# A change to a kernel

A Trainium2 kernel in raw Bass. Each change is traced through the code before it is run; then its result is given, and at the end why.

## The inputs

From the reference program:

~~~python
kernel_name = 'mk_decoder_postln_d1_seqx_r4_3a9f37'
~~~

The reference program's inputs, by name, type and shape:

~~~text
x: float32 [4, 512, 512]
ctx_2048: float32 [4, 512, 512]
L0_attn_Wq: float32 [512, 512]
L0_attn_Wkv_down: float32 [512, 128]
L0_attn_Wk_up: float32 [128, 512]
L0_attn_Wv_up: float32 [128, 512]
L0_xattn_W_qkv: float32 [1536, 512]
L0_xattn_W_o: float32 [512, 512]
L0_xattn_beta_q: float32 []
L0_xattn_beta_k: float32 []
L0_xattn_gate: float32 []
L0_xattn_log_tau: float32 []
L0_ffn_Wg: float32 [8, 512, 512]
L0_ffn_Wu: float32 [8, 512, 512]
L0_ffn_Wd: float32 [8, 512, 512]
L0_ffn_Ga: float32 [2, 512, 64]
L0_ffn_Gb: float32 [2, 64, 512]
L0_ffn_Ua: float32 [2, 512, 64]
L0_ffn_Ub: float32 [2, 64, 512]
L0_ffn_Da: float32 [2, 512, 64]
L0_ffn_Db: float32 [2, 64, 512]
L0_ffn_Wr: float32 [512, 8]
L0_ffn_temperature: float32 [1]
~~~

## The kernel

This version passes the check below. Parts that the changes do not touch are left out, as marked.

~~~python
import math
from contextlib import ExitStack
import numpy as np
import concourse.bass as bass
from concourse import mybir
from concourse.alu_op_type import AluOpType as ALU
ACT = mybir.ActivationFunctionType
AX = mybir.AxisListType.X
F32 = mybir.dt.float32
F16 = mybir.dt.float16
BF16 = mybir.dt.bfloat16
P = 128
B, S, D = 4, 512, 512
H, HD, NOPE = 16, 32, 8
ROPE = HD - NOPE
LAT = 128
E, F, R = 8, 512, 64
NL = 2
TOPK = 54
TT = S // P
DT = D // P
FT = F // P
N = B * S
NT = N // P
EPS = 1e-5
NEG = -1.0e30
SX = 16.0
SW = 64.0
SQ = 4.0
SV = 16.0
SP = 1024.0
SM = 64.0
SNM = 64.0
G = 4
# ... lines 35 to 37 left out
for _t in range(TT):
# ... lines 39 to 47 left out
        A_SEQ += [("pv", _h - 1)]
A_SEQ += [("pv", H - 1)]
# ... lines 50 to 65 stand in the diff
        C_SEQ += [(x, _c, f) for f in range(FT) for x in ("g", "u")]
    if _c:
        C_SEQ += [("d", _c - 1, t) for t in range(TT)]
C_AT = {u: n for n, u in enumerate(C_SEQ)}
# ... lines 70 to 74 left out
class Chain:
    def __init__(self, eng, sem, base=0):
        self.eng, self.sem, self.base, self.n = eng, sem, base, 0
    def link(self, ins, wait=None):
        self.n += 1
        ins.then_inc(self.sem, 1)
        (wait or self.eng.wait_ge)(self.sem, self.base + self.n)
def decoder(nc, a):
    ctx = ExitStack()
    def sem(name):
        return ctx.enter_context(nc.semaphore(name))
    def sb(stack, name, shape, dt=F32):
        return stack.enter_context(nc.sbuf_tensor(name, shape, dt))
    with ctx:
        banks = ctx.enter_context(nc.psum_tensor("banks", [P, 8, 512], F32))
        max_ps = banks[:, 0:3, :].rearrange("p b n -> p (b n)")
        st_ps = banks[:, 3:6, :].rearrange("p b n -> p (b n)")
        resid = sb(ctx, "resid", [P, NT, D])
        identf = sb(ctx, "identf", [P, P])
        ident16 = sb(ctx, "ident16", [P, P], F16)
        identb = sb(ctx, "identb", [P, P], BF16)
        eps = sb(ctx, "eps", [P, 1])
        negc = sb(ctx, "negc", [P, 1])
        stats = sb(ctx, "stats", [P, TT, 6])
        mv = sb(ctx, "mv", [P, TT, 2])
        lnv = sb(ctx, "lnv", [P, TT])
        rstd = sb(ctx, "rstd", [P, TT])
        nwt = sb(ctx, "nwt", [P, TT])
        coef = sb(ctx, "coef", [P, 8])
        wr_raw = sb(ctx, "wr_raw", [P, DT, E])
        wr16 = sb(ctx, "wr16", [P, DT, 2 * E], F16)
# ... lines 106 to 109 left out
        xT = sb(sa, "xT", [P, 2, DT, S], F16)
        cT = sb(sa, "cT", [P, 2, S], F16)
# ... lines 112 to 138 left out
        raw_ku = raw_osb[:, 512:1024]
        raw_vu = raw_osb[:, 1024:1536]
# ... lines 141 to 159 stand in the diff
        tm = sb(ca, "tm", [P, 512])
        ex = sb(ca, "ex", [P, 2, 512])
        attf = sb(ca, "attf", [P, 2, 512])
        attT = sb(ca, "attT", [P, 2, 2, 4, P], F16)
        ca.close()
        w16 = sb(ctx, "w16", [P, 2, 3, 2, 4, 512], F16)
# ... lines 166 to 175 stand in the diff
        w_loaded = sem("w_loaded")
        consts = sem("consts")
# ... lines 178 to 207 left out
        ctx_loaded = sem("ctx_loaded")
        bw_hi = sem("bw_hi")
        bw_lo = sem("bw_lo")
# ... lines 211 to 219 stand in the diff
        b_step = sem("b_step")
        b_var = sem("b_var")
        b_ln = sem("b_ln")
        b_rstd = sem("b_rstd")
        x2_written = sem("x2_written")
        x1_fetched = sem("x1_fetched")
        x2_kept = sem("x2_kept")
        stage_loaded = [sem(f"stage{m}_loaded") for m in range(3)]
        lora_loaded = sem("lora_loaded")
        la_turned = sem("la_turned")
# ... lines 230 to 235 stand in the diff
        wr_step = sem("wr_step")
        logits_ready = sem("logits_ready")
# ... lines 238 to 257 left out
        def wait_a_free(eng, b, u):
            n = A_AT[u]
            eng.wait_ge(a_drained[n % 2], b * A_PER[n % 2] + n // 2)
        def a_bank(u):
# ... lines 262 to 278 stand in the diff
            eng.wait_ge(c_ready, e * C_N + (C_AT[u] + 1))
        def wait_c_free(eng, e, u):
            n = C_AT[u]
            eng.wait_ge(c_drained[n % 8], e * (C_N // 8) + n // 8)
# ... lines 283 to 286 left out
        WN = ["Wg", "Wu", "Wd"]
        block = ctx.enter_context(nc.Block())
        @block.sync
        def _(sp):
# ... lines 291 to 310 left out
            sp.dma_start(raw_o[:, :, :], a["W_o"].rearrange("(t p) n -> p t n", p=P)).then_inc(b_loaded, 16)
            def load_x1(b):
                sp.dma_start(x1row[:, :, :], resid[:, bass.ds(b * TT, TT), :]).then_inc(x1_fetched, 16)
            def load_context(b):
# ... lines 315 to 328 stand in the diff
                    if n:
# ... lines 330 to 339 stand in the diff
                    sp.dma_start(stage[:, m], a[WN[m]][e + 1].rearrange("(t p) n -> p t n", p=P)).then_inc(stage_loaded[m], 16)
            y = a["y"].rearrange("(c t p) d -> c p t d", p=P, t=TT)
            for c in range(B):
                sp.wait_ge(y_ready, c + 1)
                sp.dma_start(y[c], resid[:, c * TT:(c + 1) * TT, :]).then_inc(y_stored, 16)
# ... lines 345 to 350 stand in the diff
            pool.memset(mask_kq[:, :], 0.0).then_inc(consts, 1)
            pool.memset(sel[:, :, :], 0.0).then_inc(consts, 1)
            pool.memset(eps[:, :], EPS).then_inc(consts, 1)
# ... lines 354 to 367 left out
            with pool.Fori(0, B) as b:
                for u in range(2 * TT):
# ... lines 370 to 380 left out
                    nc.gpsimd.tensor_tensor(rows[:, u % 2, :, half:HD], turn_b[:, :, :, 1], turn_b[:, :, :, 0],
                                            ALU.add).then_inc(roped, 1)
                for h in range(H):
# ... lines 384 to 389 stand in the diff
                    c, f = n // FT, n % FT
                    nc.gpsimd.tensor_tensor(mid16[:, c % 2, 1, f, :], midf[:, n % 2, :], mid16[:, c % 2, 0, f, :],
                                            ALU.subtract).then_inc(mid_lo, 1)
        @block.tensor
        def _(pe):
            def three(out, l, r, n, done=None):
                for i in range(n):
                    for j, (x, y) in enumerate(((0, 0), (0, 1), (1, 0))):
                        mm = nc.tensor.matmul(out, l(x, i), r(y, i), start=(i == 0 and j == 0),
                                              stop=(i == n - 1 and j == 2))
                if done is not None:
                    mm.then_inc(done, 1)
                return mm
# ... lines 403 to 504 left out
            for d in range(DT):
                if d:
                    pe.wait_ge(wo_drained, d)
                for t in range(4):
                    mm = nc.tensor.transpose(banks[:, 0, t * P:(t + 1) * P], raw_o[:, t, d * P:(d + 1) * P], identf[:, :])
# ... lines 510 to 604 stand in the diff
                    cs = slice(c * 512, (c + 1) * 512)
                    for f in range(FT):
                        for m, name in enumerate("gu"):
# ... lines 608 to 631 left out
        def _(act):
            def scaled(out, in_, scale):
                return nc.scalar.activation(out, in_, ACT.Copy, scale=scale)
# ... lines 635 to 641 left out
            with act.Fori(0, B) as b:
# ... lines 643 to 674 left out
                def exps(h):
# ... lines 676 to 682 left out
                    nc.scalar.activation(pf[:, h % 2, :], st_ps[:, 0:TRI], ACT.Exp,
                                         scale=1.0 / (SQ * SQ * math.sqrt(HD))).then_inc(exp_done, 1)
# ... lines 685 to 701 left out
                nc.scalar.activation(lnv[:, :], mv[:, :, 1], ACT.Ln, bias=eps[:, 0:1]).then_inc(ln_done, 1)
                act.wait_ge(ln_done, b + 1)
                nc.scalar.activation(rstd[:, :], lnv[:, :], ACT.Exp, scale=-0.5).then_inc(rstd_ready, 1)
# ... lines 705 to 710 stand in the diff
            for d in range(DT):
# ... lines 712 to 771 stand in the diff
            act.wait_ge(r_act, 2)
            nc.scalar.activation(rt[:, 4], rt[:, 3], ACT.Abs, bias=negc[:, 0:1]).then_inc(r_act, 1)
# ... lines 774 to 796 stand in the diff
                for c in range(B):
# ... lines 798 to 820 left out
        def _(dve):
            ts_, tt_, stt = nc.vector.tensor_scalar, nc.vector.tensor_tensor, nc.vector.scalar_tensor_tensor
            def low(out, src, hi, scale):
                return stt(out=out, in0=src, scalar=scale, in1=hi, op0=ALU.mult, op1=ALU.subtract)
# ... lines 825 to 833 left out
            def wait_apart(signal, value):
                dve.wait_ge(signal, value)
                dve.sem_inc(passed, 1)
            def refine(chain, n0, n1):
                y, t, v = rstd[:, n0:n1], nwt[:, n0:n1], mv[:, n0:n1, 1]
                chain.link(tt_(t, y, y, ALU.mult))
                chain.link(stt(out=t, in0=v, scalar=EPS, in1=t, op0=ALU.add, op1=ALU.mult))
                chain.link(ts_(t, t, -0.5, 1.5, ALU.mult, ALU.add))
                chain.link(tt_(y, y, t, ALU.mult))
            with dve.Fori(0, B) as b:
                def split(u, out, hi, scale, view=lambda x: x):
                    dve.wait_ge(a_hi, b * len(A_HI) + (A_HI.index(u) + 1))
                    low(out, view(a_bank(u)), hi, scale).then_inc(a_drained[a_slot(u)], 1)
# ... lines 847 to 921 left out
                for t in range(TT):
                    row = resid[:, b * TT + t, :]
# ... lines 924 to 929 left out
            chain.link(ts_(coef[:, 6:7], coef[:, 4:5], -1.0, 1.0, ALU.mult, ALU.add))
            chain.link(tt_(coef[:, 6:7], coef[:, 6:7], coef[:, 2:3], ALU.mult))
            chain.link(stt(out=coef[:, 6:7], in0=coef[:, 4:5], scalar=coef[:, 1:2], in1=coef[:, 6:7], op0=ALU.mult, op1=ALU.add))
# ... lines 933 to 938 stand in the diff
                wqw[:, 0].rearrange("p t n -> p (t n)"), SW).then_inc(bw_lo, 1)
# ... lines 940 to 1022 stand in the diff
            tt3 = rt[:, 2]
            dve_tmp = rt[:, 7]
            tt_(dve_tmp, rt[:, 0], rt[:, 1], ALU.add).then_inc(wr_step, 1)
# ... lines 1026 to 1041 left out
            for pick in range(2):
# ... lines 1043 to 1046 left out
                for sh in (1, 2, 4):
                    chain.link(tt_(dst[:, :, sh:E], src[:, :, sh:E], src[:, :, 0:E - sh], ALU.add))
                    chain.link(nc.vector.tensor_copy(dst[:, :, 0:sh], src[:, :, 0:sh]))
                    src, dst = dst, src
# ... lines 1051 to 1063 left out
            chain.link(tt_(w, w, msk, ALU.add))
            chain.link(nc.vector.tensor_reduce(wsum, w, AX, ALU.add))
            chain.link(ts_(wsum, wsum, 1e-8, None, ALU.max))
# ... lines 1067 to 1092 stand in the diff
                def hidden(c):
                    for f in range(FT):
# ... lines 1095 to 1105 left out
                def add(c):
                    for t in range(TT):
                        u = ("d", c, t)
                        wait_c_filled(dve, e, u)
                        row = resid[:, c * TT + t, :]
                        stt(out=row, in0=c_bank(u), scalar=wt[:, c * TT + t, bass.ds(e, 1)], in1=row,
                            op0=ALU.mult, op1=ALU.add).then_inc(c_drained[C_AT[u] % 8], 1)
                for c in range(B + 1):
                    if c < B:
# ... lines 1115 to 1120 stand in the diff
                    for m in range(3):
                        low_w((pair * 2 + par) + 2, par, m)
            for par in range(2):
                expert(E - 2 + par, par)
            chain = Chain(dve, f_step)
            for c in range(B):
                for t in range(TT):
                    wait_c_drained(dve, E - 1, ("d", c, t))
                    row = resid[:, c * TT + t, :]
# ... lines 1130 to 1137 left out
                for t in range(TT):
                    row = resid[:, c * TT + t, :]
                    ins = ts_(row, row, mv[:, t, 0:1], rstd[:, t:t + 1], ALU.subtract, ALU.mult)
                    if t < TT - 1:
                        chain.link(ins)
# ... lines 1143 to 1153 stand in the diff
    emb = np.arange(S, dtype=np.float32)[:, None] * freqs[None, :].astype(np.float32)
    c, s = np.cos(emb), np.sin(emb)
    both = np.stack([np.stack([c, s], -1), np.stack([s, c], -1)])
# ... lines 1157 to 1180 left out
~~~

## The check

Each version is built for the chip and then run in the instruction-level simulator with its race detector on. The run must end, and the outputs must be finite and agree with the reference within bounds. A version can fail by a data race, a semaphore race, a deadlock, NaN or inf, wrong values, a read of memory that it has not written, or a refusal by the build. The simulator fills memory that was never written with NaN and refuses most reads of bytes that still belong to an earlier tile.

## Change 1, to the kernel above

~~~diff
--- before.py
+++ after.py
@@ -50,16 +50,29 @@
 A_AT = {u: n for n, u in enumerate(A_SEQ)}
 A_N = len(A_SEQ)
 A_PER = [(A_N + 1) // 2, A_N // 2]
-B_SEQ = [("cT", d) for d in range(DT)] + [("A", d) for d in range(DT)] + [("CW", n) for n in range(4)]
-B_SEQ += [("xT", 0), ("xT", 1), ("sc", 0), ("xT", 2), ("sc", 1), ("xT", 3), ("sc", 2), ("sc", 3)]
-for _t in range(TT):
-    B_SEQ += [("aT", _t), ("out", _t)]
-    if _t:
-        B_SEQ += [("x2", _t - 1)]
-B_SEQ += [("x2", TT - 1)]
-B_AT = {u: n for n, u in enumerate(B_SEQ)}
-B_N = len(B_SEQ)
-assert B_N % 8 == 0
+B_BODY = [("aT", 0), ("cT", 0), ("cT", 1), ("out", 0), ("cT", 2), ("cT", 3), ("top", 1), ("norm", 0),
+          ("A", 0), ("A", 1), ("A", 2), ("aT", 1), ("out", 1), ("A", 3), ("xT", 0), ("xT", 1), ("top", 2), ("norm", 1),
+          ("sc", 0), ("aT", 2), ("out", 2), ("top", 3), ("norm", 2), ("xT", 2), ("sc", 1), ("aT", 3), ("out", 3),
+          ("sc", 2), ("xT", 3), ("norm", 3), ("first", 0), ("sc", 3), ("CW", 0), ("CW", 1), ("ln", 0), ("CW", 2), ("CW", 3),
+          ("x2", 0), ("x2", 1), ("x2", 2), ("x2", 3)]
+B_FIRST = [(k, t) for k in ("cT", "A") for t in range(4)]
+B_FIRST += [("xT", 0), ("xT", 1), ("sc", 0), ("xT", 2), ("sc", 1), ("xT", 3), ("sc", 2), ("sc", 3), ("first", 0)]
+B_FIRST += [("CW", t) for t in range(4)]
+B_LAST = [("aT", 0), ("out", 0), ("lr", 0), ("top", 1), ("norm", 0), ("aT", 1), ("out", 1), ("lr", 1), ("top", 2),
+          ("norm", 1), ("aT", 2), ("out", 2), ("lr", 2), ("top", 3), ("norm", 2), ("aT", 3), ("out", 3), ("lr", 3), ("norm", 3),
+          ("lr", 4), ("ln", 0), ("x2", 0), ("x2", 1), ("x2", 2), ("x2", 3), ("lr", 5)]
+B_BANK = {"aT": (0, 1, 0, 1), "out": (2, 3, 2, 3), "x2": (0, 1, 2, 3), "cT": (4, 5, 6, 7), "A": (4, 5, 6, 7),
+          "CW": (4, 5, 6, 7), "xT": (4, 5, 4, 5), "sc": (6, 7, 6, 7)}
+B_NEXT = ("cT", "A", "CW", "xT", "sc")
+def bank_before(seq, n, earlier):
+    at = lambda u: B_BANK[u[0]][u[1]] if u[0] in B_BANK else None
+    for m in range(n - 1, -1, -1):
+        if at(seq[m]) == at(seq[n]):
+            return seq[m], False
+    for u in reversed(earlier):
+        if at(u) == at(seq[n]):
+            return u, True
+    return None, False
 C_SEQ = []
 for _c in range(B + 1):
     if _c < B:
@@ -141,19 +154,23 @@
         sa.close()
         x2T = sb(ctx, "x2T", [P, 2, DT, N], F16)
         stage = sb(ctx, "stage", [P, 3, 4, 512])
+        la_raw = sb(ctx, "la_raw", [P, 4, R])
+        lb_raw = sb(ctx, "lb_raw", [R, 512])
+        laT = sb(ctx, "laT", [R, 2, 512], F16)
+        lb16 = sb(ctx, "lb16", [R, 2, 512], F16)
+        fold = sb(ctx, "fold", [P, 2, 512])
         ca = ctx.enter_context(ExitStack())
         c_raw = sb(ca, "c_raw", [P, 4, D])
         cxT = sb(ca, "cxT", [P, 2, DT, 512], F16)
         wqw = sb(ca, "wqw", [P, 2, 4, D], F16)
         woT = sb(ca, "woT", [P, 2, DT, D], F16)
-        raw_q = sb(ca, "raw_q", [P, 4, D])
-        raw_o = sb(ca, "raw_o", [P, 4, D])
         kq = sb(ca, "kq", [P, 2, DT, 512], F16)
         cw = sb(ca, "cw", [P, 2, 4, D], F16)
         x1row = sb(ca, "x1row", [P, TT, D])
         x2row = sb(ca, "x2row", [P, TT, D])
         x1T = sb(ca, "x1T", [P, 2, 2, DT, P], F16)
         tsc = sb(ca, "tsc", [P, 4, 512])
+        raw_q, raw_o = x2row, tsc
         wk = sb(ca, "wk", [P, 2, 512])
         top8 = sb(ca, "top8", [P, 7, 8])
         small = sb(ca, "small", [P, 2, 4])
@@ -166,10 +183,6 @@
         mid16 = sb(ctx, "mid16", [P, 2, 2, FT, 512], F16)
         sil = sb(ctx, "sil", [P, 2, 512])
         midf = sb(ctx, "midf", [P, 2, 512])
-        la_raw = sb(ctx, "la_raw", [P, 4, R])
-        lb_raw = sb(ctx, "lb_raw", [R, 512])
-        laT = sb(ctx, "laT", [R, 2, 512], F16)
-        lb16 = sb(ctx, "lb16", [R, 2, 512], F16)
         rt = sb(ctx, "rt", [P, 14, NT, E])
         rs1 = sb(ctx, "rs1", [P, 8, NT])
         wt = sb(ctx, "wt", [P, NT, E])
@@ -211,9 +224,9 @@
         wo_ready = sem("wo_ready")
         wo_hi = sem("wo_hi")
         wo_drained = sem("wo_drained")
-        b_ready = sem("b_ready")
-        b_hi = sem("b_hi")
-        b_drained = [sem(f"b_bank{k}_drained") for k in range(8)]
+        b_ready = {k: sem(f"b_{k}_ready") for k in B_BANK}
+        b_hi = {k: sem(f"b_{k}_hi") for k in B_BANK}
+        b_drained = {k: sem(f"b_{k}_drained") for k in B_BANK}
         top_step = sem("top_step")
         ex_ready = sem("ex_ready")
         att_ready = sem("att_ready")
@@ -230,6 +243,7 @@
         lora_hi = sem("lora_hi")
         lora_lo = sem("lora_lo")
         lora_mm = sem("lora_mm")
+        lora_out = sem("lora_out")
         lora_added = sem("lora_added")
         e_hi = sem("e_hi")
         e_lo = sem("e_lo")
@@ -262,17 +276,11 @@
             return banks[:, 6 + a_slot(u), :]
         A_HI = [("xT", d) for d in range(DT)] + [("c",)] + [("v", t) for t in range(TT)]
         def b_bank(u):
-            return banks[:, B_AT[u] % 8, :]
-        def wait_b_filled(eng, b, u):
-            eng.wait_ge(b_ready, b * B_N + (B_AT[u] + 1))
-        def wait_b_drained(eng, b, u):
-            n = B_AT[u]
-            eng.wait_ge(b_drained[n % 8], b * (B_N // 8) + (n // 8 + 1))
-        def wait_b_free(eng, b, u):
-            n = B_AT[u]
-            eng.wait_ge(b_drained[n % 8], b * (B_N // 8) + n // 8)
-        B_SPLIT = [u for u in B_SEQ if u[0] not in ("sc", "out")]
-        B_HI = {u: n for n, u in enumerate(B_SPLIT)}
+            return banks[:, B_BANK[u[0]][u[1]], :]
+        def count(b, u):
+            return b * 4 + (u[1] + 1)
+        def upto(b, u):
+            return b * 4 + (u[1] + 1 + FREE)
         def c_bank(u):
             return banks[:, C_AT[u] % 8, :]
         def wait_c_filled(eng, e, u):
@@ -315,14 +323,13 @@
                 sp.dma_start(c_raw[:, :, :], a["ctx"][b].rearrange("(t p) d -> p t d", p=P)).then_inc(ctx_loaded, 16)
             load_context(0)
             load_x1(0)
-            with sp.Fori(0, B - 1) as b:
-                wait_b_filled(sp, b, ("cT", DT - 1))
-                load_context(b + 1)
-                sp.wait_ge(b_var, b * TT + TT)
-                load_x1(b + 1)
             for m in range(3):
                 sp.dma_start(stage[:, m], a[WN[m]][0].rearrange("(t p) n -> p t n", p=P)).then_inc(stage_loaded[m], 16)
-            sp.wait_ge(x2_kept, 16 * B)
+            with sp.Fori(0, B - 1) as b:
+                sp.wait_ge(b_ready["cT"], upto(b, ("cT", 3)))
+                load_context(b + 1)
+                sp.wait_ge(b_ready["xT"], upto(b, ("xT", 3)))
+                load_x1(b + 1)
             for e in range(NL):
                 for m in range(3):
                     n = 3 * e + m
@@ -330,10 +337,9 @@
                         sp.wait_ge(lora_lo, 2 * n)
                     sp.dma_start(la_raw[:, :, :], a[LORA[m][0]][e].rearrange("(t p) r -> p t r", p=P)).then_inc(lora_loaded, 16)
                     sp.dma_start(lb_raw[:, :], a[LORA[m][1]][e]).then_inc(lora_loaded, 16)
-                if e == 0:
-                    for m in range(3):
-                        sp.wait_ge(e_lo, m + 1)
-                        sp.dma_start(stage[:, m], a[WN[m]][1].rearrange("(t p) n -> p t n", p=P)).then_inc(stage_loaded[m], 16)
+                    if 1 <= n <= 3:
+                        sp.wait_ge(e_lo, n)
+                        sp.dma_start(stage[:, n - 1], a[WN[n - 1]][1].rearrange("(t p) n -> p t n", p=P)).then_inc(stage_loaded[n - 1], 16)
             with sp.Fori(1, E - 1) as e:
                 for m in range(3):
                     sp.wait_ge(e_lo, e * 3 + (m + 1))
@@ -345,6 +351,8 @@
             sp.wait_ge(y_stored, 16 * B)
         @block.gpsimd
         def _(pool):
+            for s in [att_ready, x2_kept] + [d[k] for d in (b_ready, b_drained) for k in B_BANK]:
+                pool.sem_inc(s, FREE)
             for t in (identf, ident16, identb):
                 pool.memset(t[:, :], 0.0).then_inc(consts, 1)
             pool.memset(mask_qk[:, :], 0.0).then_inc(consts, 1)
@@ -384,6 +392,12 @@
                     pool.wait_ge(p_hi, b * H + (h + 1))
                     nc.gpsimd.tensor_tensor(plo[:, h % 2, 0:POOL_COLS], pf[:, h % 2, 0:POOL_COLS],
                                             phi[:, h % 2, 0:POOL_COLS], ALU.subtract).then_inc(p_lo_pool, 1)
+            for n in range(2 * 3 * TT):
+                m, t = n // TT % 3, n % TT
+                if t == 0:
+                    pool.wait_ge(stage_loaded[m], 16 * (n // (3 * TT) + 1))
+                pool.wait_ge(lora_out, n + 1)
+                nc.gpsimd.tensor_tensor(stage[:, m, t, :], stage[:, m, t, :], fold[:, n % 2, :], ALU.add).then_inc(lora_added, 1)
             with pool.Fori(0, E) as e:
                 for n in range(B * FT):
                     pool.wait_ge(mid_hi, e * (B * FT) + (n + 1))
@@ -510,95 +524,84 @@
                 mm.then_inc(wo_ready, 1)
             pe.wait_ge(wo_drained, DT)
             pe.wait_ge(bw_lo, 1)
-            with pe.Fori(0, B) as b:
-                pe.wait_ge(ctx_loaded, b * 16 + 16)
-                for d in range(DT):
-                    u = ("cT", d)
-                    wait_b_free(pe, b, u)
-                    for t in range(4):
-                        mm = nc.tensor.transpose(b_bank(u)[:, t * P:(t + 1) * P], c_raw[:, t, d * P:(d + 1) * P], identf[:, :])
-                    mm.then_inc(b_ready, 1)
-                for d in range(DT):
-                    wait_b_drained(pe, b, ("cT", d))
-                for d in range(DT):
-                    wait_b_free(pe, b, ("A", d))
-                    three(b_bank(("A", d)), lambda x, i: wqw[:, x, i, d * P:(d + 1) * P], lambda y, i: cxT[:, y, i, :], 4, b_ready)
+            def low_rank(n):
+                pe.wait_ge(lora_loaded, 32 * (n + 1))
+                if n:
+                    pe.wait_ge(lora_lo, 2 * n)
                 for t in range(4):
-                    wait_b_free(pe, b, ("CW", t))
-                    three(b_bank(("CW", t)), lambda x, i: cxT[:, x, i, t * P:(t + 1) * P], lambda y, i: woT[:, y, i, :], 4, b_ready)
-                def turn_x(t, name, src):
-                    u = (name, t)
-                    wait_b_free(pe, b, u)
-                    for d in range(DT):
-                        mm = nc.tensor.transpose(b_bank(u)[:, d * P:(d + 1) * P], src(d), identf[:, :])
-                    mm.then_inc(b_ready, 1)
-                def scores(t):
-                    u = ("sc", t)
-                    wait_b_drained(pe, b, ("xT", t))
-                    if t == 0:
-                        for d in range(DT):
-                            wait_b_drained(pe, b, ("A", d))
-                    wait_b_free(pe, b, u)
-                    three(b_bank(u), lambda x, i: x1T[:, t % 2, x, i, :], lambda y, i: kq[:, y, i, :], DT, b_ready)
-                def weighted(t):
-                    pe.wait_ge(att_ready, b * TT + (t + 1))
-                    turn_x(t, "aT", lambda n: attf[:, t % 2, n * P:(n + 1) * P])
-                    wait_b_drained(pe, b, ("aT", t))
-                    if t == 0:
-                        for n in range(4):
-                            wait_b_drained(pe, b, ("CW", n))
-                    u = ("out", t)
-                    wait_b_free(pe, b, u)
-                    three(b_bank(u), lambda x, i: attT[:, t % 2, x, i, :], lambda y, i: cw[:, y, i, :], 4, b_ready)
-                def turn_x2(t):
-                    pe.wait_ge(x2_written, b * TT + (t + 1))
-                    turn_x(t, "x2", lambda d: x2row[:, t, d * P:(d + 1) * P])
-                def turn_x1(t):
-                    turn_x(t, "xT", lambda d: x1row[:, t, d * P:(d + 1) * P])
-                pe.wait_ge(x1_fetched, b * 16 + 16)
-                turn_x1(0)
-                turn_x1(1)
-                scores(0)
-                turn_x1(2)
-                scores(1)
-                turn_x1(3)
-                scores(2)
-                scores(3)
-                for t in range(TT):
-                    weighted(t)
-                    if t:
-                        turn_x2(t - 1)
-                turn_x2(TT - 1)
-            for t in range(TT):
-                wait_b_drained(pe, B - 1, ("x2", t))
-            for t in range(8):
-                pe.wait_ge(b_drained[t], B * (B_N // 8))
+                    mm = nc.tensor.transpose(banks[0:R, 4, t * P:(t + 1) * P], la_raw[:, t, :], identf[:, :])
+                mm.then_inc(la_turned, 1)
+                pe.wait_ge(lora_lo, 2 * (n + 1))
+                for t in range(4):
+                    ts = slice(t * P, (t + 1) * P)
+                    if 4 * n + t >= 3:
+                        pe.wait_ge(lora_out, 4 * n + t - 2)
+                    three(banks[:, 5 + (4 * n + t) % 3, :], lambda x, i: laT[:, x, ts], lambda y, i: lb16[:, y, :], 1, lora_mm)
+            def cross(seq, b, nxt, earlier):
+                for n, (k, t) in enumerate(seq):
+                    u = (k, t)
+                    own = nxt if k in B_NEXT else b
+                    if k in B_BANK:
+                        v, before = bank_before(seq, n, earlier)
+                        if v is not None:
+                            of = nxt if v[0] in B_NEXT else b
+                            pe.wait_ge(b_drained[v[0]], upto(of - 1 if before else of, v))
+                        bank = b_bank(u)
+                    if k == "cT":
+                        if t == 0:
+                            pe.wait_ge(ctx_loaded, own * 16 + 16)
+                        for i in range(4):
+                            mm = nc.tensor.transpose(bank[:, i * P:(i + 1) * P], c_raw[:, i, t * P:(t + 1) * P], identf[:, :])
+                        mm.then_inc(b_ready[k], 1)
+                    elif k == "A":
+                        if t == 0:
+                            pe.wait_ge(b_drained["cT"], upto(own, ("cT", 3)))
+                        three(bank, lambda x, i: wqw[:, x, i, t * P:(t + 1) * P], lambda y, i: cxT[:, y, i, :], 4, b_ready[k])
+                    elif k == "CW":
+                        three(bank, lambda x, i: cxT[:, x, i, t * P:(t + 1) * P], lambda y, i: woT[:, y, i, :], 4, b_ready[k])
+                    elif k in ("xT", "aT", "x2"):
+                        if k == "xT" and t == 0:
+                            pe.wait_ge(x1_fetched, own * 16 + 16)
+                        if k == "aT":
+                            pe.wait_ge(att_ready, upto(own, u))
+                        if k == "x2":
+                            pe.wait_ge(x2_written, count(own, u))
+                        src = {"xT": x1row[:, t, :], "aT": attf[:, t % 2, :], "x2": x2row[:, t, :]}[k]
+                        for i in range(4):
+                            mm = nc.tensor.transpose(bank[:, i * P:(i + 1) * P], src[:, i * P:(i + 1) * P], identf[:, :])
+                        mm.then_inc(b_ready[k], 1)
+                    elif k == "sc":
+                        pe.wait_ge(b_drained["xT"], upto(own, ("xT", t)))
+                        if t == 0:
+                            pe.wait_ge(b_drained["A"], upto(own, ("A", 3)))
+                        three(bank, lambda x, i: x1T[:, t % 2, x, i, :], lambda y, i: kq[:, y, i, :], DT, b_ready[k])
+                    elif k == "out":
+                        pe.wait_ge(b_drained["aT"], upto(own, ("aT", t)))
+                        if t == 0:
+                            pe.wait_ge(b_drained["CW"], upto(own, ("CW", 3)))
+                        three(bank, lambda x, i: attT[:, t % 2, x, i, :], lambda y, i: cw[:, y, i, :], 4, b_ready[k])
+                    elif k == "lr":
+                        low_rank(t)
+            cross(B_FIRST, None, 0, [])
+            for k in ("A", "CW", "xT", "sc"):
+                pe.wait_ge(b_drained[k], upto(0, (k, 3)))
+            with pe.Fori(0, B - 1) as b:
+                cross(B_BODY, b, b + 1, B_BODY)
+            for k in ("CW", "sc"):
+                pe.wait_ge(b_drained[k], upto(B - 1, (k, 3)))
+            cross(B_LAST, B - 1, B, B_BODY)
+            for k in ("aT", "out", "x2"):
+                pe.wait_ge(b_drained[k], upto(B - 1, (k, 3)))
             pe.wait_ge(wr_step, 2)
             for t in range(NT):
                 ts = slice(t * P, (t + 1) * P)
-                out = banks[:, 7, t * 16:(t + 1) * 16]
+                out = banks[:, 0, t * 16:(t + 1) * 16]
                 for i in range(DT):
                     for x in range(2):
                         mm = nc.tensor.matmul(out, x2T[:, x, i, ts], wr16[:, i, :], start=(i == 0 and x == 0),
                                               stop=(i == DT - 1 and x == 1))
             mm.then_inc(logits_ready, 1)
-            def low_rank(e, m):
-                n = 3 * e + m
-                pe.wait_ge(lora_loaded, 32 * (n + 1))
-                if n:
-                    pe.wait_ge(lora_added, 4 * n)
-                for t in range(4):
-                    mm = nc.tensor.transpose(banks[0:R, 0, t * P:(t + 1) * P], la_raw[:, t, :], identf[:, :])
-                mm.then_inc(la_turned, 1)
-                pe.wait_ge(lora_lo, 2 * (n + 1))
-                for t in range(4):
-                    ts = slice(t * P, (t + 1) * P)
-                    three(banks[:, 1 + t, :], lambda x, i: laT[:, x, ts], lambda y, i: lb16[:, y, :], 1, lora_mm)
-            for m in range(3):
-                low_rank(0, m)
-            for m in range(3):
-                low_rank(1, m)
-            pe.wait_ge(lora_added, 24)
+            pe.wait_ge(lora_out, 24)
             pe.wait_ge(r_act, 1)
             def expert(e, par):
                 def ffn_in(c):
@@ -705,6 +708,7 @@
             act.wait_ge(s_loaded, 96)
             nc.scalar.activation(coef[:, 4:5], coef[:, 0:1], ACT.Exp, scale=-1.0).then_inc(coef_act, 1)
             nc.scalar.activation(coef[:, 5:6], coef[:, 3:4], ACT.Exp).then_inc(coef_act, 1)
+            scaled(wr16[:, :, 0:E], wr_raw[:, :, :], SW).then_inc(wr_step, 1)
             act.wait_ge(x1_written, NT)
             act.wait_ge(b_loaded, 32)
             scaled(wqw[:, 0], raw_q[:, :, :], SW).then_inc(bw_hi, 1)
@@ -712,60 +716,65 @@
                 act.wait_ge(wo_ready, d + 1)
                 scaled(woT[:, 0, d, :], banks[:, 0, :], SW).then_inc(wo_hi, 1)
             act.wait_ge(coef_step, COEF_STEPS)
-            with act.Fori(0, B) as b:
-                def high(u, dst, scale):
-                    wait_b_filled(act, b, u)
-                    scaled(dst, b_bank(u).rearrange("p (t n) -> p t n", n=dst.shape[-1]) if len(dst.shape) == 3 else b_bank(u),
-                           scale).then_inc(b_hi, 1)
-                act.wait_ge(att_ready, b * TT)
-                for d in range(DT):
-                    high(("cT", d), cxT[:, 0, d, :], SX)
-                for d in range(DT):
-                    high(("A", d), kq[:, 0, d, :], 1.0 / SW)
+            def low_rank(n):
+                act.wait_ge(la_turned, n + 1)
+                if n:
+                    act.wait_ge(lora_mm, 4 * n)
+                scaled(laT[:, 0, :], banks[0:R, 4, :], SW).then_inc(lora_hi, 1)
+                scaled(lb16[:, 0, :], lb_raw[:, :], SW).then_inc(lora_hi, 1)
                 for t in range(4):
-                    high(("CW", t), cw[:, 0, t, :], 1.0 / SW)
-                def high_x1(t):
-                    high(("xT", t), x1T[:, t % 2, 0], SX)
-                def evac_scores(t):
-                    u = ("sc", t)
-                    wait_b_filled(act, b, u)
-                    nc.scalar.activation(tsc[:, t, :], b_bank(u), ACT.Copy, scale=coef[:, 7:8]).then_inc(b_drained[B_AT[u] % 8], 1)
-                def exps_of(t):
-                    act.wait_ge(top_step, b * (TT * TOP_STEPS) + (t * TOP_STEPS + 2))
-                    if t >= 2:
-                        act.wait_ge(att_ready, b * TT + (t - 1))
-                    nc.scalar.activation(ex[:, t % 2, :], tsc[:, t, :], ACT.Exp, bias=small[:, t % 2, 0:1]).then_inc(ex_ready, 1)
-                def ln_tile(t):
-                    act.wait_ge(b_var, b * TT + (t + 1))
-                    nc.scalar.activation(lnv[:, t:t + 1], mv[:, t, 1:2], ACT.Ln, bias=eps[:, 0:1]).then_inc(b_ln, 1)
-                    act.wait_ge(b_ln, b * TT + (t + 1))
-                    nc.scalar.activation(rstd[:, t:t + 1], lnv[:, t:t + 1], ACT.Exp, scale=-0.5).then_inc(b_rstd, 1)
-                def high_x2(t):
-                    cols = bass.ds(b * S + t * P, P)
-                    high(("x2", t), x2T[:, 0, :, cols], SX)
-                high_x1(0)
-                high_x1(1)
-                evac_scores(0)
-                high_x1(2)
-                evac_scores(1)
-                high_x1(3)
-                evac_scores(2)
-                evac_scores(3)
-                exps_of(0)
-                for t in range(TT):
-                    high(("aT", t), attT[:, t % 2, 0], SP)
-                    if t + 1 < TT:
-                        exps_of(t + 1)
-                    ln_tile(t)
-                    if t:
-                        high_x2(t - 1)
-                high_x2(TT - 1)
-                act.dma_start(resid[:, bass.ds(b * TT, TT), :], x2row[:, :, :]).then_inc(x2_kept, 16)
+                    i = 4 * n + t
+                    act.wait_ge(lora_mm, i + 1)
+                    if i >= 2:
+                        act.wait_ge(lora_added, i - 1)
+                    scaled(fold[:, i % 2, :], banks[:, 5 + i % 3, :], 1.0 / (SW * SW)).then_inc(lora_out, 1)
+                if n < 3:
+                    act.wait_ge(lora_added, 4 * (n + 1))
+                    scaled(w16[:, 0, n, 0], stage[:, n], SW).then_inc(e_hi, 1)
+            def cross(seq, b, nxt):
+                for k, t in seq:
+                    u = (k, t)
+                    own = nxt if k in B_NEXT else b
+                    if k in ("cT", "A", "CW", "xT", "aT", "x2"):
+                        act.wait_ge(b_ready[k], upto(own, u))
+                        if k == "CW" and t == 0:
+                            act.wait_ge(b_ready["out"], upto(own - 1, ("out", 3)))
+                        if k == "aT":
+                            act.wait_ge(b_ready["out"], upto(own, u) - 2)
+                        dst = {"cT": lambda: cxT[:, 0, t, :], "A": lambda: kq[:, 0, t, :], "CW": lambda: cw[:, 0, t, :],
+                               "xT": lambda: x1T[:, t % 2, 0], "aT": lambda: attT[:, t % 2, 0],
+                               "x2": lambda: x2T[:, 0, :, bass.ds(own * S + t * P, P)]}[k]()
+                        src = b_bank(u) if len(dst.shape) == 2 else b_bank(u).rearrange("p (t n) -> p t n", n=P)
+                        scale = {"cT": SX, "A": 1.0 / SW, "CW": 1.0 / SW, "xT": SX, "aT": SP, "x2": SX}[k]
+                        scaled(dst, src, scale).then_inc(b_hi[k], 1)
+                        if u == ("x2", 3):
+                            act.dma_start(resid[:, bass.ds(own * TT, TT), :], x2row[:, :, :]).then_inc(x2_kept, 16)
+                    elif k == "sc":
+                        act.wait_ge(b_ready[k], upto(own, u))
+                        act.wait_ge(att_ready, upto(own - 1, u))
+                        nc.scalar.activation(tsc[:, t, :], b_bank(u), ACT.Copy, scale=coef[:, 7:8]).then_inc(b_drained[k], 1)
+                    elif k in ("top", "first"):
+                        g = (b if k == "top" else nxt) * TT + t
+                        act.wait_ge(top_step, g * TOP_STEPS + 2)
+                        act.wait_ge(att_ready, g - 1 + FREE)
+                        nc.scalar.activation(ex[:, t % 2, :], tsc[:, t, :], ACT.Exp, bias=small[:, t % 2, 0:1]).then_inc(ex_ready, 1)
+                    elif k == "ln":
+                        act.wait_ge(b_var, b * TT + TT)
+                        nc.scalar.activation(lnv[:, :], mv[:, :, 1], ACT.Ln, bias=eps[:, 0:1]).then_inc(b_ln, 1)
+                        act.wait_ge(b_ln, b + 1)
+                        nc.scalar.activation(rstd[:, :], lnv[:, :], ACT.Exp, scale=-0.5).then_inc(b_rstd, 1)
+                    elif k == "lr":
+                        low_rank(t)
+            act.wait_ge(bw_lo, 1)
+            act.wait_ge(wo_drained, DT)
+            cross(B_FIRST, None, 0)
+            with act.Fori(0, B - 1) as b:
+                cross(B_BODY, b, b + 1)
+            act.wait_ge(b_drained["CW"], upto(B - 1, ("CW", 3)))
+            cross(B_LAST, B - 1, B)
             act.wait_ge(x2_written, NT)
-            act.wait_ge(x2_kept, 16 * B)
-            scaled(wr16[:, :, 0:E], wr_raw[:, :, :], SW).then_inc(wr_step, 1)
             act.wait_ge(logits_ready, 1)
-            scaled(rt[:, 0:2].rearrange("p a t e -> p t a e"), banks[:, 7, 0:NT * 16].rearrange("p (t a e) -> p t a e", t=NT, a=2),
+            scaled(rt[:, 0:2].rearrange("p a t e -> p t a e"), banks[:, 0, 0:NT * 16].rearrange("p (t a e) -> p t a e", t=NT, a=2),
                    1.0 / (SX * SW)).then_inc(r_act, 1)
             act.wait_ge(r_step, 2)
             nc.scalar.activation(rt[:, 3], rt[:, 2], ACT.Sigmoid).then_inc(r_act, 1)
@@ -774,23 +783,8 @@
             act.wait_ge(r_act, 3)
             nc.scalar.activation(rt[:, 5], rt[:, 4], ACT.Exp, scale=-1.0 / 0.1).then_inc(r_act, 1)
             nc.scalar.activation(rt[:, 6], rt[:, 4], ACT.Exp, scale=-1.0 / 0.3).then_inc(r_act, 1)
-            def low_rank(e, m):
-                n = 3 * e + m
-                act.wait_ge(la_turned, n + 1)
-                if n:
-                    act.wait_ge(lora_mm, 4 * n)
-                scaled(laT[:, 0, :], banks[0:R, 0, :], SW).then_inc(lora_hi, 1)
-                scaled(lb16[:, 0, :], lb_raw[:, :], SW).then_inc(lora_hi, 1)
             for m in range(3):
-                low_rank(0, m)
-            for m in range(3):
-                act.wait_ge(stage_loaded[m], 16)
-                act.wait_ge(lora_added, 4 * (m + 1))
-                scaled(w16[:, 0, m, 0], stage[:, m], SW).then_inc(e_hi, 1)
-            for m in range(3):
-                low_rank(1, m)
-            for m in range(3):
-                act.wait_ge(stage_loaded[m], 32)
+                act.wait_ge(b_ready["out"], upto(B - 1, ("out", 3)))
                 act.wait_ge(lora_added, 4 * (m + 4))
                 scaled(w16[:, 1, m, 0], stage[:, m], SW).then_inc(e_hi, 1)
             def expert(e, par):
@@ -933,6 +927,8 @@
             chain.link(ts_(coef[:, 6:7], coef[:, 6:7], D ** -0.5, 1.0 / (SX * SX), ALU.mult, ALU.mult))
             chain.link(tt_(coef[:, 7:8], coef[:, 6:7], coef[:, 5:6], ALU.mult))
             assert chain.n == COEF_STEPS
+            dve.wait_ge(wr_step, 1)
+            low(wr16[:, :, E:2 * E], wr_raw[:, :, :], wr16[:, :, 0:E], SW).then_inc(wr_step, 1)
             dve.wait_ge(x1_written, NT)
             dve.wait_ge(bw_hi, 1)
             low(wqw[:, 1].rearrange("p t n -> p (t n)"), raw_q[:, :, :].rearrange("p t n -> p (t n)"),
@@ -940,83 +936,78 @@
             for d in range(DT):
                 dve.wait_ge(wo_hi, d + 1)
                 low(woT[:, 1, d, :], banks[:, 0, :], woT[:, 0, d, :], SW).then_inc(wo_drained, 1)
-            with dve.Fori(0, B) as b:
-                def split(u, out, hi, scale):
-                    dve.wait_ge(b_hi, b * len(B_SPLIT) + (B_HI[u] + 1))
-                    bank = b_bank(u)
-                    if len(out.shape) == 3:
-                        bank = bank.rearrange("p (t n) -> p t n", n=out.shape[-1])
-                    low(out, bank, hi, scale).then_inc(b_drained[B_AT[u] % 8], 1)
-                for d in range(DT):
-                    split(("cT", d), cxT[:, 1, d, :], cxT[:, 0, d, :], SX)
-                for d in range(DT):
-                    split(("A", d), kq[:, 1, d, :], kq[:, 0, d, :], 1.0 / SW)
-                for t in range(4):
-                    split(("CW", t), cw[:, 1, t, :], cw[:, 0, t, :], 1.0 / SW)
-                for t in range(TT):
-                    split(("xT", t), x1T[:, t % 2, 1], x1T[:, t % 2, 0], SX)
-                top = Chain(dve, top_step, b * (TT * TOP_STEPS))
-                chain = Chain(dve, b_step, b * (TT * B_STEPS))
-                def top_k(t):
-                    wait_b_drained(dve, b, ("sc", t))
-                    wait_apart(att_ready, b * TT + t)
-                    sm = small[:, t % 2]
-                    src = tsc[:, t, :]
-                    top.link(nc.vector.max(top8[:, 0, :], src))
-                    top.link(ts_(sm[:, 0:1], top8[:, 0, 0:1], -1.0, None, ALU.mult))
-                    top.link(ts_(tm[:, :], src, sm[:, 0:1], None, ALU.add), wait_apart)
-                    for r in range((TOPK - 1) // 8):
-                        top.link(nc.vector.match_replace(wk[:, r % 2, :], top8[:, r, :], src, -3.0e38), wait_apart)
-                        src = wk[:, r % 2, :]
-                        top.link(nc.vector.max(top8[:, r + 1, :], src), wait_apart)
-                    last = (TOPK - 1) % 8
-                    top.link(ts_(sm[:, 1:2], top8[:, (TOPK - 1) // 8, last:last + 1], sm[:, 0:1], None, ALU.add))
-                    dve.wait_ge(ex_ready, b * TT + (t + 1))
-                    if t >= 2:
-                        wait_b_filled(dve, b, ("aT", t - 2))
-                    stt(out=attf[:, t % 2, :], in0=tm[:, :], scalar=sm[:, 1:2], in1=ex[:, t % 2, :], op0=ALU.is_ge,
-                        op1=ALU.mult, accum_out=sm[:, 2:3]).then_inc(att_ready, 1)
-                def turned(t):
-                    split(("aT", t), attT[:, t % 2, 1], attT[:, t % 2, 0], SP)
-                def norm(t):
-                    sm = small[:, t % 2]
-                    dve.wait_ge(att_ready, b * TT + (t + 1))
-                    chain.link(nc.vector.reciprocal(sm[:, 3:4], sm[:, 2:3]))
-                    chain.link(ts_(sm[:, 3:4], sm[:, 3:4], 1.0 / (SP * SX), None, ALU.mult))
-                    u = ("out", t)
-                    wait_b_filled(dve, b, u)
-                    if t == 0:
-                        dve.wait_ge(x2_kept, b * 16)
-                    row = x2row[:, t, :]
-                    stt(out=row, in0=b_bank(u), scalar=sm[:, 3:4], in1=x1row[:, t, :], op0=ALU.mult, op1=ALU.add)\
-                        .then_inc(b_drained[B_AT[u] % 8], 1)
-                    n = B_AT[u]
-                    wait_apart(b_drained[n % 8], b * (B_N // 8) + (n // 8 + 1))
-                    chain.link(nc.vector.bn_stats(stats[:, t, :], row), wait_apart)
-                    nc.vector.bn_aggr(mv[:, t, :], stats[:, t, :]).then_inc(b_var, 1)
-                def finish(t):
-                    row = x2row[:, t, :]
-                    dve.wait_ge(b_rstd, b * TT + (t + 1))
-                    refine(chain, t, t + 1)
-                    ts_(row, row, mv[:, t, 0:1], rstd[:, t:t + 1], ALU.subtract, ALU.mult).then_inc(x2_written, 1)
-                def low_x2(t):
-                    cols = bass.ds(b * S + t * P, P)
-                    split(("x2", t), x2T[:, 1, :, cols], x2T[:, 0, :, cols], SX)
-                top_k(0)
-                for t in range(TT):
-                    turned(t)
-                    if t + 1 < TT:
-                        top_k(t + 1)
-                    norm(t)
-                    finish(t)
-                    if t:
-                        low_x2(t - 1)
-                low_x2(TT - 1)
-                assert top.n == TT * TOP_STEPS, top.n
-                assert chain.n == TT * B_STEPS, chain.n
-            dve.wait_ge(x2_kept, 16 * B)
-            dve.wait_ge(wr_step, 1)
-            low(wr16[:, :, E:2 * E], wr_raw[:, :, :], wr16[:, :, 0:E], SW).then_inc(wr_step, 1)
+            def low_w(e, par, m):
+                dve.wait_ge(e_hi, e * 3 + (m + 1))
+                low(w16[:, par, m, 1].rearrange("p t n -> p (t n)"), stage[:, m].rearrange("p t n -> p (t n)"),
+                    w16[:, par, m, 0].rearrange("p t n -> p (t n)"), SW).then_inc(e_lo, 1)
+            def low_rank(n):
+                for k, (dst, src) in enumerate(((laT, banks[0:R, 4, :]), (lb16, lb_raw[:, :]))):
+                    dve.wait_ge(lora_hi, 2 * n + k + 1)
+                    low(dst[:, 1, :], src, dst[:, 0, :], SW).then_inc(lora_lo, 1)
+            def top_k(t, b, top):
+                g = b * TT + t
+                dve.wait_ge(b_drained["sc"], upto(b, ("sc", t)))
+                wait_apart(att_ready, g + FREE)
+                sm = small[:, t % 2]
+                src = tsc[:, t, :]
+                top.link(nc.vector.max(top8[:, 0, :], src))
+                top.link(ts_(sm[:, 0:1], top8[:, 0, 0:1], -1.0, None, ALU.mult))
+                top.link(ts_(tm[:, :], src, sm[:, 0:1], None, ALU.add), wait_apart)
+                for r in range((TOPK - 1) // 8):
+                    top.link(nc.vector.match_replace(wk[:, r % 2, :], top8[:, r, :], src, -3.0e38), wait_apart)
+                    src = wk[:, r % 2, :]
+                    top.link(nc.vector.max(top8[:, r + 1, :], src), wait_apart)
+                last = (TOPK - 1) % 8
+                top.link(ts_(sm[:, 1:2], top8[:, (TOPK - 1) // 8, last:last + 1], sm[:, 0:1], None, ALU.add))
+                dve.wait_ge(ex_ready, g + 1)
+                dve.wait_ge(b_ready["aT"], g - 1 + FREE)
+                stt(out=attf[:, t % 2, :], in0=tm[:, :], scalar=sm[:, 1:2], in1=ex[:, t % 2, :], op0=ALU.is_ge,
+                    op1=ALU.mult, accum_out=sm[:, 2:3]).then_inc(att_ready, 1)
+            def cross(seq, b, nxt):
+                chain = None if b is None else Chain(dve, b_step, b * B_STEPS)
+                for k, t in seq:
+                    u = (k, t)
+                    own = nxt if k in B_NEXT else b
+                    if k in ("cT", "A", "CW", "xT", "aT", "x2"):
+                        dve.wait_ge(b_hi[k], count(own, u))
+                        dst = {"cT": lambda h: cxT[:, h, t, :], "A": lambda h: kq[:, h, t, :], "CW": lambda h: cw[:, h, t, :],
+                               "xT": lambda h: x1T[:, t % 2, h], "aT": lambda h: attT[:, t % 2, h],
+                               "x2": lambda h: x2T[:, h, :, bass.ds(own * S + t * P, P)]}[k]
+                        src = b_bank(u) if len(dst(0).shape) == 2 else b_bank(u).rearrange("p (t n) -> p t n", n=P)
+                        scale = {"cT": SX, "A": 1.0 / SW, "CW": 1.0 / SW, "xT": SX, "aT": SP, "x2": SX}[k]
+                        low(dst(1), src, dst(0), scale).then_inc(b_drained[k], 1)
+                    elif k in ("top", "first"):
+                        of = b if k == "top" else nxt
+                        top_k(t, of, Chain(dve, top_step, (of * TT + t) * TOP_STEPS))
+                    elif k == "norm":
+                        sm = small[:, t % 2]
+                        dve.wait_ge(att_ready, upto(b, u))
+                        chain.link(nc.vector.reciprocal(sm[:, 3:4], sm[:, 2:3]))
+                        chain.link(ts_(sm[:, 3:4], sm[:, 3:4], 1.0 / (SP * SX), None, ALU.mult))
+                        dve.wait_ge(b_ready["out"], upto(b, ("out", t)))
+                        if t == 0:
+                            dve.wait_ge(x2_kept, b * 16 + FREE)
+                        row = x2row[:, t, :]
+                        stt(out=row, in0=b_bank(("out", t)), scalar=sm[:, 3:4], in1=resid[:, b * TT + t, :], op0=ALU.mult,
+                            op1=ALU.add).then_inc(b_drained["out"], 1)
+                        wait_apart(b_drained["out"], upto(b, ("out", t)))
+                        chain.link(nc.vector.bn_stats(stats[:, t, :], row), wait_apart)
+                        nc.vector.bn_aggr(mv[:, t, :], stats[:, t, :]).then_inc(b_var, 1)
+                    elif k == "ln":
+                        dve.wait_ge(b_rstd, b + 1)
+                        refine(chain, 0, TT)
+                        for i in range(TT):
+                            row = x2row[:, i, :]
+                            ts_(row, row, mv[:, i, 0:1], rstd[:, i:i + 1], ALU.subtract, ALU.mult).then_inc(x2_written, 1)
+                    elif k == "lr":
+                        low_rank(t)
+                        if 1 <= t <= 3:
+                            low_w(0, 0, t - 1)
+                assert chain is None or chain.n == B_STEPS, chain.n
+            cross(B_FIRST, None, 0)
+            with dve.Fori(0, B - 1) as b:
+                cross(B_BODY, b, b + 1)
+            cross(B_LAST, B - 1, B)
             chain = Chain(dve, r_step)
             chain.link(nc.vector.reciprocal(temp[:, 1:2], temp[:, 0:1]))
             dve.wait_ge(r_act, 1)
@@ -1067,26 +1058,6 @@
             chain.link(nc.vector.reciprocal(wsum, wsum))
             chain.link(ts_(wsum, wsum, 1.0 / (SM * SW), None, ALU.mult))
             chain.link(tt_(wt[:, :, :], w, over(wsum), ALU.mult))
-            def low_rank(e, m):
-                n = 3 * e + m
-                for k, (dst, src) in enumerate(((laT, banks[0:R, 0, :]), (lb16, lb_raw[:, :]))):
-                    dve.wait_ge(lora_hi, 2 * n + k + 1)
-                    low(dst[:, 1, :], src, dst[:, 0, :], SW).then_inc(lora_lo, 1)
-                dve.wait_ge(stage_loaded[m], 16 * (e + 1))
-                for t in range(4):
-                    dve.wait_ge(lora_mm, 4 * n + t + 1)
-                    stt(out=stage[:, m, t, :], in0=banks[:, 1 + t, :], scalar=1.0 / (SW * SW), in1=stage[:, m, t, :],
-                        op0=ALU.mult, op1=ALU.add).then_inc(lora_added, 1)
-            def low_w(e, par, m):
-                dve.wait_ge(e_hi, e * 3 + (m + 1))
-                low(w16[:, par, m, 1].rearrange("p t n -> p (t n)"), stage[:, m].rearrange("p t n -> p (t n)"),
-                    w16[:, par, m, 0].rearrange("p t n -> p (t n)"), SW).then_inc(e_lo, 1)
-            for m in range(3):
-                low_rank(0, m)
-            for m in range(3):
-                low_w(0, 0, m)
-            for m in range(3):
-                low_rank(1, m)
             for m in range(3):
                 low_w(1, 1, m)
             def expert(e, par):
@@ -1115,6 +1086,7 @@
                         hidden(c)
                     if c:
                         add(c - 1)
+            dve.wait_ge(x2_kept, 16 * B + FREE)
             with dve.Fori(0, E // 2 - 1) as pair:
                 for par in range(2):
                     expert(pair * 2 + par, par)
@@ -1143,11 +1115,12 @@
                     else:
                         ins.then_inc(y_ready, 1)
                         dve.wait_ge(y_ready, c + 1)
+FREE = 16
 AHEAD = 5
 POOL_COLS = 896
 A_NORM = 1 + 4 * TT - 1 + 4
 TOP_STEPS = 3 + 2 * ((TOPK - 1) // 8) + 1
-B_STEPS = 3 + 4
+B_STEPS = 3 * TT + 4
 COEF_STEPS = 7
 def rotary_tables():
     freqs = np.float32(1.0) / np.float32(10000.0) ** (np.arange(0, ROPE, 2, dtype=np.float32) / np.float32(ROPE))
~~~

### Trace

1. Hunks in order.
 - Schedules: one `B_SEQ` becomes `B_BODY`, `B_FIRST`, `B_LAST`. Static banks: `aT` 0/1, `out` 2/3, `x2` 0–3, `cT`/`A`/`CW` 4–7, `xT` 4/5, `sc` 6/7.
 - SBUF: LoRA buffers and `fold` move ahead of `ca`; `raw_q, raw_o = x2row, tsc`.
 - Semaphores: per-kind `b_ready`, `b_hi`, `b_drained`, and a new `lora_out`. `upto` adds `FREE`=16.
 - SP: stage loads move early; second-expert stage loads join the LoRA loop.
 - Pool: initial `sem_inc`; adds `fold` into `stage`.
 - PE, ACT, DVE: `cross`; low-rank work joins the last batch; logits move to bank 0; `wr16` is made earlier; `norm` reads `resid`.
 - Tail: DVE waits `x2_kept`; `B_STEPS = 3 * TT + 4`.

2. Space. New permanent buffers take 1024+2048+2048+2048+4096=11264 B. `ca` loses two 8192 B buffers, so its peak falls by 5120 B. The later region from `w16` to `wt` is 49152+16384+4096+4096+7168+512+512=81920 B, below the new `ca` (about 96.5 KB). Space is not a risk.

3. Do the aliases collide? `raw_q` in `x2row` is read by ACT (`bw_hi`) and DVE (`bw_lo`). DVE is also its next writer, in `norm`, after `dve.wait_ge(bw_hi, 1)`. `raw_o` in `tsc` is read by PE; ACT writes `tsc` only after all `wo_ready`. Shapes agree at [P,4,512]. The waits before their DMAs are on left-out lines, as are those before the early stage load; `load_x1(0)`, which reads finished `resid`, precedes the latter.

4. FREE. Pool adds 16 to `att_ready`, `x2_kept` and every `b_ready` and `b_drained`, not to `b_hi`, which uses plain `count`. Trip b=0: `aT` 0 on bank 0 waits for `x2` 0 of batch -1, -4+1+16=13, met. Batch 3's final `CW`: 12+4+16=32, and 16 increments plus 16 gives 32. The add stands on Pool before the `consts` increments. `x2_kept` is nonzero at its first DMA use, while the Trainium skill's DMA page asks for zero there. Numerically `b * 16 + FREE` still counts whole DMAs: 16, 32, 48, 64, finally 80. This remains a rule risk, but no printed line shows a refusal.

5. Bank reuse, `B_BODY`. `cT` 0 on bank 4 finds `CW` 0 of the prior pass: of = b+1-1 = b, value 4b+17. `A` 0 follows `cT` 0, `xT` 0 follows `A` 0, `xT` 2 follows `xT` 0, `CW` 0 follows `xT` 2. Bank 6 runs `cT` 2, `A` 2, `sc` 0, `sc` 2, `CW` 2. `x2` 2 follows `out` 2 on bank 2. Each has a `b_drained` wait, and DVE's low pass follows ACT's `b_hi`, so no two engines share a bank unordered.

6. Are SBUF operands overwritten early? `kq` for b+1 is written after `b_ready["A"]`, and PE issued `sc` 3 of b earlier; the skill's TensorE page says matmuls complete in program order. `cw` waits for `out` 3 of own-1. `attT` waits `upto(own, u) - 2`. `x1T[1]` is rewritten by `xT` 3 after `sc` 1. `tsc[t]` waits `att_ready` of the previous batch's tile t. `attf` for g waits for `aT` g-2; for `first` 0, that is `aT` 2. `small[0]` is reused by `top` 2 after `norm` 0 and by `first` after `norm` 2.

7. `x1row` and `resid`. With `norm` off `x1row`, its readers are `xT` transposes; `load_x1(b + 1)` waits for `xT` 3. `norm` reads `resid` rows of b; the ACT DMA overwriting them comes after `x2` 3, whose PE side waited on all four `x2_written`. The next `norm` 0 waits for that DMA before reusing `x2row`.

8. Chain counts. Each `norm` links reciprocal, scale and `bn_stats`: 12, plus `refine` 4, gives 16 = `B_STEPS`. `top_k` links 3+12+1=16 = `TOP_STEPS`, with base (4·of+t)·16. `ln` needs `b_var` 4b+4; ACT reaches the next `rstd` write after `x2` 3, so the old `rstd` reads have completed.

9. Can the engines block one another in `B_BODY`? `aT` 1 needs `att_ready` from `top` 1, which stands earlier; ACT's exp and DVE's `top_k` stand at the same position, DVE giving step 2 before it needs `ex_ready`. `sc` 0 needs all `A` and `xT` 0, all earlier. SP's b=0 trip needs only `cT` 3 and `xT` 3 of batch 0, both in `B_FIRST`. All orders agree.

10. Low rank, n=0: PE turns `la_raw`, ACT and DVE split, PE writes banks 5, 6, 7, 5. The fourth waits `lora_out` 1. ACT's `fold[i % 2]` at i=2 waits `lora_added` 1. Pool adds into `stage[0]`; ACT waits `lora_added` 4 and raises `e_hi` 1. DVE makes `e_lo` 1 at `lr` 1, after `low_rank(1)`. SP issued n=1's LoRA loads before its `e_lo` 1 wait, so no cycle forms. At n=3 Pool needs `stage_loaded[0]` 32, already issued at n=1. Last: `lora_out` 24 guards PE's experts. GpSimd touches only SBUF here.

11. Does early `w16` overwrite live `ca` data? Each m takes 8192 B: `w16[:,0]` covers `c_raw`, `cxT`, `wqw`; `w16[:,1]` covers `woT`, `kq`, `cw`. ACT enters `B_LAST` after `b_drained["CW"]` of batch 3, so the first three are finished. The second half waits for `out` 3. Each half is protected.

12. The removed ACT `x2_kept` wait: `mid16` lies over `x1row` and `x2row`, `sil` over `x1T`, `midf` over the lower half of `tsc`, `rt` over its upper half and `wk`. DVE waits `16 * B + FREE` before experts; `add` on `resid` follows. The `midf` and `mid16` hi producers are partly left out, but the printed Pool line shows the low half depends on `midf`. `rt` is written after `logits_ready`, which follows all `x2`.

13. Logits on bank 0: PE waits for `x2` 3 drained, so bank 0 is clear; ACT's read raises `r_act` 1, awaited before experts. `wr16` hi and low give `wr_step` 1 and 2; the `wr_raw` load is on left-out lines. That closes on printed counts.

14. Weighing: no ordering gap or cycle was found. The riskiest new access is ACT's write of `w16[:, 0, n, 0]` over `c_raw`, closed by `act.wait_ge(b_drained["CW"], upto(B - 1, ("CW", 3)))`. Residual doubt is the preloaded DMA semaphore and unseen setup waits. The forecast is that it passes.

Verdict before the run: it passes the check (chance of passing: 77 in 100).

### Result

The version passed the check.

## Why change 1 passed

A near version failed with a data race:

~~~text
PsumBankConflict: PSUM bank conflict (core 0): Activation READ(banks) and the earlier PE WRITE(banks) both use PSUM bank 7, partitions 0-31, and nothing orders them: the earlier instruction is PE instruction #4716 and engine Activation is only synchronized with PE instructions through #4672.
Prior Instruction I-2659 :  PE Matmult out=[dt.float32@banks_set+3664:[[4096, 128], [1, 16]]] in=[dt.float16@wr16_set+16:[[64, 128], [1, 16]], dt.float16@x2T_set+10880:[[16384, 128], [1, 128]]] start_tensor_calc=False stop_tensor_calc=False tile_size=(128, 128) tile_position=(0, 0) 
[cut]
~~~

From that version to this one:

~~~diff
--- before.py
+++ after.py
@@ -596,5 +596,5 @@
             for t in range(NT):
                 ts = slice(t * P, (t + 1) * P)
-                out = banks[:, 7, t * 16:(t + 1) * 16]
+                out = banks[:, 0, t * 16:(t + 1) * 16]
                 for i in range(DT):
                     for x in range(2):
@@ -775,5 +775,5 @@
             act.wait_ge(x2_written, NT)
             act.wait_ge(logits_ready, 1)
-            scaled(rt[:, 0:2].rearrange("p a t e -> p t a e"), banks[:, 7, 0:NT * 16].rearrange("p (t a e) -> p t a e", t=NT, a=2),
+            scaled(rt[:, 0:2].rearrange("p a t e -> p t a e"), banks[:, 0, 0:NT * 16].rearrange("p (t a e) -> p t a e", t=NT, a=2),
                    1.0 / (SX * SW)).then_inc(r_act, 1)
             act.wait_ge(r_step, 2)
~~~

The place most easily broken is the router logits' PSUM bank. This version runs `low_rank(5)` just before them, and its tiles use `banks[:, 5 + (4 * n + t) % 3, :]`. The last tile is 4·5+3 = 23, and 5 + 23 % 3 = 7. ACT reads that bank into `fold` after `lora_mm` 24. PE meets `pe.wait_ge(lora_out, 24)` only after the logits, and `wr_step` says nothing about that read.

`out = banks[:, 0, t * 16:(t + 1) * 16]` keeps it right. Low rank uses banks 4 to 7. Bank 0's previous user is `x2` 0, and PE has waited for `b_drained["x2"]` through `x2` 3. ACT then reads after `logits_ready`.

The near version put the logits in bank 7. Its offset 3664 = 7·512 + 5·16 is tile t=5. The operand offsets give i=1, x=1, the 44th logits matmul. 4716 − 44 = 4672, the last PE instruction ACT was synchronized with, which fits the final low-rank matmul. So the read is tile 23's.

The rule, in the message and on the skill's PSUM page, is that two engines may not touch one bank and quadrant unordered; the page reports error 1004 and wrong data on trn2. The near version's chip behaviour is not run.

The trace in hindsight. Step 13 decided it: "PE waits for `x2` 3 drained, so bank 0 is clear". It did not note that `lora_out` 24 comes after the logits, so bank 7 would have been open, though step 10 had listed banks 5, 6, 7.

One false step, 2: "New permanent buffers take" 11264 B. Only `fold`, 4096 B, is new; the other 7168 B were permanent already and moved. The 5120 B fall in the peak stands.

Steps 3, 12 and 13 leaned on left-out lines (the setup loads, the `mid16` hi producers, the `wr_raw` load). The pass settles in the simulator the doubt over preloading `x2_kept`, and those guards; neither is settled for the chip.

To carry over. When work is moved in front of a PSUM user, list the banks of the last tiles modulo the rotation, one per bank, and check that the next writer waits for those tiles' drains, not merely for their matmuls, or uses a bank outside the rotation whose own previous user it has waited to see drained.
